# A change to a kernel

A Trainium2 kernel in Tile for eight cores. Each change is traced through the code before it is run; then its result is given, and at the end why.

## The inputs

From the reference program:

~~~python
kernel_name = 'mk_adj_preln_d2_adj_r2_6ce142'
_drawn_inputs = setup_float32
def setup_float32(seed: int=0):
    np.random.seed(seed)
    _w = jnp.asarray
    def _rec_inputs():
        import jax
        import jax.numpy as jnp
        _gk = jax.random.key(0)
        x = -0.0002928 + 1 * jax.random.normal(jax.random.fold_in(_gk, 1), (4096, 256), jnp.float32)
        _w = (1.0 + jnp.arange(4096, dtype=jnp.float32)) ** (-0.5)
        _w = _w / _w.mean()
        _pij = jnp.clip(0.000488281 * _w[:, None] * _w[None, :], 0.0, 1.0)
        _a = jax.random.uniform(jax.random.fold_in(_gk, 2), (4096, 4096)) < _pij
        _af = _a.astype(jnp.float32)
        adj = _af
        return (x, adj)
    x, adj = _rec_inputs()
    def _L0_gnn_setup():
        import jax, jax.numpy as jnp
        import numpy as np
        N = 4096
        D_IN = 256
        HEADS = 8
        DPH = 256 // HEADS
        EDGE_P = 0.01
        key = jax.random.key(0)
        k1, k2, k3 = jax.random.split(key, 3)
        H = jax.random.normal(k1, (N, D_IN), dtype=jnp.float32)
        adj = (jax.random.uniform(k2, (N, N)) < EDGE_P).astype(jnp.float32)
        limit = float(np.sqrt(6.0 / (D_IN + DPH)))
        W = jax.random.uniform(k3, (HEADS, D_IN, DPH), jnp.float32, -limit, limit)
        b = jnp.zeros((HEADS, DPH), jnp.float32)
        return {'H': H, 'adj': adj, 'W': W, 'b': b}
    _L0_gnn_all = _L0_gnn_setup()
    _L0_gnn_in = {k: v for k, v in _L0_gnn_all.items() if k in ('W', 'b')}
    del _L0_gnn_all
    def _L1_gnn_setup():
        import jax, jax.numpy as jnp
        import numpy as np
        N = 4096
        DIN = 256
        DOUT = 256
        key = jax.random.key(0)
        k1, k2, k3 = jax.random.split(key, 3)
        H_in = jax.random.normal(k1, (N, DIN), dtype=jnp.float32)
        u = jax.random.uniform(k2, (N, N), dtype=jnp.float32)
        upper = (u < 0.005).astype(jnp.float32)
        upper = jnp.triu(upper, k=1)
        A = upper + upper.T
        limit = np.sqrt(6.0 / (DIN + DOUT)).astype(np.float32)
        W = jax.random.uniform(k3, (DIN, DOUT), dtype=jnp.float32, minval=-limit, maxval=limit)
        return {'H_in': H_in, 'A': A, 'W': W}
    _L1_gnn_all = _L1_gnn_setup()
    _L1_gnn_in = {k: v for k, v in _L1_gnn_all.items() if k in ('W',)}
    del _L1_gnn_all
    return {'x': x, 'adj': adj, 'L0_gnn_W': _L0_gnn_in['W'], 'L0_gnn_b': _L0_gnn_in['b'], 'L1_gnn_W': _L1_gnn_in['W']}
def setup_float32(seed=0):
    import zlib
    import numpy as np
    out = dict(_drawn_inputs(seed))
    spreads = {'L0_gnn_b': (0.0, 0.1)}
    factors = {}
    for name, (base, spread) in spreads.items():
        noise = np.random.default_rng([zlib.crc32(name.encode()), seed]).standard_normal(out[name].shape)
        drawn = base * np.exp(spread * noise) if base else spread * noise
        out[name] = jnp.asarray(drawn.astype(out[name].dtype))
    for name, factor in factors.items():
        out[name] = (out[name] * factor).astype(out[name].dtype)
    return out
def setup_inputs():
    return {k: jnp.asarray(v).astype(jnp.bfloat16) for k, v in setup_float32(0).items()}
~~~

## The kernel

This version passes the check below.

~~~python
from concourse import bass, mybir
from concourse.masks import make_identity
AF = mybir.ActivationFunctionType
ALU = mybir.AluOpType
ET = mybir.EngineType
ALL = ("core_a", "core_b", "hbm")
NT = 4
NC = 16
D = 256
HW = 272
def input_shard_spec():
    return {"x": (ALL, None), "adj": (ALL, None)}
def kernel(tc, ins, outs):
    nc = tc.nc
    bf = mybir.dt.bfloat16
    f32 = mybir.dt.float32
    x, adj = ins["x"], ins["adj"]
    W0, b0, W1 = ins["L0_gnn_W"], ins["L0_gnn_b"], ins["L1_gnn_W"]
    out = outs[0]
    groups = [list(range(8))]
    with (
        tc.sbuf_pool(name="sb", bufs=1) as sb,
        tc.sbuf_pool(name="wk", bufs=2) as wk,
        tc.psum_pool(name="tp", bufs=2) as tpp,
        tc.psum_pool(name="mm", bufs=2) as mmp,
        tc.psum_pool(name="l1", bufs=1) as l1p,
    ):
        xo = [sb.tile([128, D], bf, name=f"xo{t}") for t in range(NT)]
        an = [sb.tile([128, 4, 1024], bf, name=f"an{t}") for t in range(NT)]
        H = [sb.tile([128, 8, HW], bf, name=f"H{t}") for t in range(NT)]
        G = [sb.tile([128, 8, D], bf, name=f"G{t}") for t in range(NT)]
        O = [sb.tile([128, 8, D], bf, name=f"O{t}") for t in range(NT - 1)]
        O3 = [sb.tile([128, 8, D // 2], bf, name=f"O3{i}") for i in range(2)]
        adjT = [sb.tile([128, NC, 128], f32, name=f"adjT{t}") for t in range(NT)]
        x1 = [sb.tile([128, D], f32, name=f"x1_{t}") for t in range(NT)]
        xb = [sb.tile([128, D], f32, name=f"xb{t}") for t in range(NT)]
        g = [sb.tile([128, D], bf, name=f"g_{t}") for t in range(NT)]
        dinv = [sb.tile([128, 1], f32, name=f"dinv{t}") for t in range(NT)]
        w0 = sb.tile([128, 2, 8, 32], bf, name="w0")
        w1 = sb.tile([128, 2, D], bf, name="w1")
        bb = sb.tile([128, D], bf, name="bb")
        eps = sb.tile([128, 1], f32, name="eps")
        warm = sb.tile([128, 1], f32, name="warm")
        idb = sb.tile([128, 128], bf, name="idb")
        w0v = w0[:].rearrange("k c h e -> k c (h e)")
        def load_x(eng, t):
            eng.dma_start(out=xo[t][:], in_=x[t * 128 : (t + 1) * 128, :])
        def load_adj(t):
            for q in range(4):
                r0 = t * 128 + q * 32
                nc.sync.dma_start(
                    out=an[t][:, q], in_=adj[r0 : r0 + 32, :].rearrange("i (p m) -> p i m", p=4)
                )
        def flip(t, q):
            src = an[t][:, q].bitcast(f32).rearrange("k (b t j c) -> k t c b j", b=2, t=4, j=16)
            nc.vector.transpose(out=adjT[t][:, :, 32 * q : 32 * q + 32], in_=src)
        def lhs(t, s):
            return adjT[t][:, s // 2].bitcast(bf).rearrange("k (n e) -> k n e", e=2)[:, :, s % 2]
        with (
            tc.collective(
                replica_groups=groups,
                shared_outs=[h[:, :, :D] for h in H] + [a[:] for a in G + O + O3],
                sems=13,
            ) as cc,
            tc.manual_schedule(
                engines={ET.PE, ET.DVE, ET.Activation, ET.Pool, ET.SP}
            ),
        ):
            nsem = [0]
            def gather(dst, src):
                sem = cc.sems[nsem[0]]
                nsem[0] += 1
                inc = cc.remote_dma_broadcast_einops(
                    dst, src, remote_sem=sem, repeat="R (j s) f -> S (R j) s f", sizes={"j": 16}
                )
                cc.wait_inc(sem, inc, acquire=[dst])
            nc.vector.memset(eps[:], 1e-5)
            load_x(nc.sync, 0)
            load_x(nc.sync, 1)
            load_x(nc.scalar, 2)
            load_x(nc.scalar, 3)
            nc.scalar.activation(out=warm[:], in_=eps[:], func=AF.Sqrt)
            load_adj(0)
            load_adj(1)
            for c in range(2):
                nc.sync.dma_start(
                    out=w0[:, c], in_=W0[:, c * 128 : (c + 1) * 128, :].rearrange("h k e -> k h e")
                )
            nc.sync.dma_start(out=bb[:], in_=b0[:, :].flatten().partition_broadcast(128))
            load_adj(2)
            nc.sync.dma_start(out=w1[:], in_=W1[:, :].rearrange("(c k) d -> k c d", c=2))
            load_adj(3)
            for t in range(NT):
                nc.gpsimd.memset(H[t][:, :, D : D + 1], 1.0)
            make_identity(nc, idb[:])
            st0 = [sb.tile([128, 6], f32, name=f"st0_{t}") for t in range(NT)]
            mv0 = [sb.tile([128, 2], f32, name=f"mv0_{t}") for t in range(NT)]
            sc0 = [sb.tile([128, 1], f32, name=f"sc0_{t}") for t in range(NT)]
            hc = [sb.tile([128, D], f32, name=f"hc{t}") for t in range(NT)]
            hn = [sb.tile([128, D], bf, name=f"hn{t}") for t in range(NT)]
            def stats(t):
                nc.vector.bn_stats(out=st0[t][:], in_=xo[t][:])
                nc.vector.bn_aggr(out=mv0[t][:], in_=st0[t][:])
                nc.scalar.activation(out=sc0[t][:], in_=mv0[t][:, 1:2], func=AF.Sqrt, bias=eps[:])
            def norm(t):
                nc.vector.tensor_scalar(
                    out=hc[t][:], in0=xo[t][:], scalar1=mv0[t][:, 0:1], scalar2=0.0, op0=ALU.subtract, op1=ALU.max
                )
                nc.vector.reciprocal(out=sc0[t][:], in_=sc0[t][:])
                nc.vector.tensor_scalar(
                    out=hn[t][:], in0=hc[t][:], scalar1=sc0[t][:], scalar2=None, op0=ALU.mult
                )
                gather(H[t][:, :, :D], hn[t][:])
            stats(0)
            norm(0)
            stats(1)
            norm(1)
            stats(2)
            norm(2)
            stats(3)
            norm(3)
            for t in range(NT):
                nc.gpsimd.tensor_tensor(out=xb[t][:], in0=xo[t][:], in1=bb[:], op=ALU.add)
            for t in range(2):
                for q in range(4):
                    flip(t, q)
            later = []
            count = [0]
            def run_due():
                while later and later[0][0] <= count[0]:
                    later.pop(0)[1]()
            def step(fn):
                fn()
                count[0] += 1
                run_due()
            def at(delay, fn):
                later.append((count[0] + delay, fn))
                later.sort(key=lambda e: e[0])
            acc0 = {}
            def unit0(t, k):
                if k == 0:
                    acc0[t] = mmp.tile([128, 512], f32, tag="mm", name=f"acc0_{t}")
                for s in range(8):
                    step(
                        lambda: nc.tensor.matmul(
                            acc0[t][:, : D + 1], lhs(t, 8 * k + s), H[k][:, s, : D + 1],
                            start=(k == 0 and s == 0), stop=(k == 3 and s == 7),
                        )
                    )
                if k == 3:
                    end0(t)
            def end0(t):
                acc = acc0[t]
                ah = wk.tile([128, D], bf, name="ah")
                mv = wk.tile([128, 2], f32, name="mv")
                st = wk.tile([128, 6], f32, name="st")
                sc = wk.tile([128, 2], f32, name="sc")
                ahT = wk.tile([128, 2, 128], bf, name="ahT")
                h1 = wk.tile([128, D], bf, name="h1")
                h1T = wk.tile([128, 2, 128], bf, name="h1T")
                nc.scalar.copy(out=ah[:], in_=acc[:, :D])
                nc.scalar.activation(out=sc[:, 0:1], in_=acc[:, D : D + 1], func=AF.Sqrt, bias=1.0)
                def turn(src, dst):
                    p = tpp.tile([128, 2, 128], bf, tag="tp", name="turn")
                    for c in range(2):
                        nc.tensor.transpose(p[:, c], src[:, c * 128 : (c + 1) * 128], idb[:])
                    nc.scalar.copy(out=dst[:], in_=p[:])
                def m1():
                    up = tpp.tile([128, D], f32, tag="tp", name="up")
                    for c in range(2):
                        nc.tensor.matmul(up[:], ahT[:, c], w0v[:, c], start=c == 0, stop=c == 1)
                    nc.vector.reciprocal(out=dinv[t][:], in_=sc[:, 0:1])
                    nc.vector.tensor_tensor(out=x1[t][:], in0=up[:], in1=xb[t][:], op=ALU.add)
                    nc.vector.bn_stats(out=st[:], in_=x1[t][:])
                    nc.vector.bn_aggr(out=mv[:], in_=st[:])
                    nc.vector.tensor_scalar(
                        out=h1[:], in0=x1[t][:], scalar1=mv[:, 0:1], scalar2=0.0, op0=ALU.subtract, op1=ALU.max
                    )
                    nc.scalar.activation(out=sc[:, 1:2], in_=mv[:, 1:2], func=AF.Sqrt, bias=eps[:])
                def m2():
                    gp = tpp.tile([128, D], f32, tag="tp", name="gp")
                    for c in range(2):
                        nc.tensor.matmul(gp[:], h1T[:, c], w1[:, c], start=c == 0, stop=c == 1)
                    nc.vector.tensor_tensor(out=sc[:, 1:2], in0=sc[:, 0:1], in1=sc[:, 1:2], op=ALU.mult)
                    nc.vector.reciprocal(out=sc[:, 1:2], in_=sc[:, 1:2])
                    nc.vector.tensor_scalar(
                        out=g[t][:], in0=gp[:], scalar1=sc[:, 1:2], scalar2=None, op0=ALU.mult
                    )
                    gather(G[t][:], g[t][:])
                at(4, lambda: turn(ah, ahT))
                at(9, m1)
                at(24, lambda: turn(h1, h1T))
                at(29, m2)
            acc1 = [l1p.tile([128, 512], f32, name=f"acc1_{t}") for t in range(NT)]
            def unit1(t, k, c0=0, c1=D):
                for s in range(8):
                    step(
                        lambda: nc.tensor.matmul(
                            acc1[t][:, c0:c1], lhs(t, 8 * k + s), G[k][:, s, c0:c1],
                            start=(k == 0 and s == 0), stop=False,
                        )
                    )
            def end1(t, dst, c0=0, c1=D):
                w = c1 - c0
                nc.tensor.matmul(acc1[t][:, c0:c1], idb[:], g[t][:, c0:c1], start=False, stop=True)
                y = wk.tile([128, w], f32, name="y")
                o = sb.tile([128, w], bf, name=f"o{t}_{c0}")
                nc.scalar.activation(out=y[:], in_=acc1[t][:, c0:c1], func=AF.Relu, scale=dinv[t][:])
                nc.vector.tensor_tensor(out=o[:], in0=y[:], in1=x1[t][:, c0:c1], op=ALU.add)
                gather(dst[:], o[:])
                ov = out[:, :].rearrange("(r t j s) d -> t r j s d", r=8, t=4, j=16)[t]
                if w == D:
                    nc.sync.dma_start(out=ov.rearrange("r j s d -> r j (s d)"), in_=dst[:])
                else:
                    ov = out[:, :].rearrange("(r t j s) d -> t r j s d", r=8, t=4, j=16)[t]
                    for r in range(8):
                        nc.sync.dma_start(out=ov[r, :, :, c0:c1], in_=dst[16 * r : 16 * r + 16])
            for t, k in ((0, 0), (0, 1), (0, 2), (1, 0), (1, 1), (1, 2)):
                unit0(t, k)
            for q in range(4):
                flip(2, q)
            unit0(0, 3)
            unit0(1, 3)
            unit0(2, 0)
            for q in range(4):
                flip(3, q)
            for k in range(1, 4):
                unit0(2, k)
            for k in range(4):
                unit0(3, k)
            for t in range(2):
                for k in range(3):
                    unit1(t, k)
            for t in range(2):
                unit1(t, 3)
                end1(t, O[t])
            for k in range(4):
                unit1(2, k)
            end1(2, O[2])
            for i in range(2):
                for k in range(4):
                    unit1(3, k, 128 * i, 128 * i + 128)
                end1(3, O3[i], 128 * i, 128 * i + 128)
~~~

## The check

Each version is built for the chip and then run in the instruction-level simulator with its race detector on. The run must end, and the outputs must be finite and agree with the reference within bounds. A version can fail by a data race, a semaphore race, a deadlock, NaN or inf, wrong values, a read of memory that it has not written, or a refusal by the build. The simulator fills memory that was never written with NaN and refuses most reads of bytes that still belong to an earlier tile. Tile gives a tile its slot at its first write; tiles of one tag take their slots in the order in which the code first writes them, while other ready work may be reordered; a deadlock over slots is found when the kernel is built.

## Change 1, to the kernel above

~~~diff
--- before.py
+++ after.py
@@ -31,6 +31,7 @@
         G = [sb.tile([128, 8, D], bf, name=f"G{t}") for t in range(NT)]
         O = [sb.tile([128, 8, D], bf, name=f"O{t}") for t in range(NT - 1)]
         O3 = [sb.tile([128, 8, D // 2], bf, name=f"O3{i}") for i in range(2)]
+        zz = sb.tile([128, D], bf, name="zz")
         adjT = [sb.tile([128, NC, 128], f32, name=f"adjT{t}") for t in range(NT)]
         x1 = [sb.tile([128, D], f32, name=f"x1_{t}") for t in range(NT)]
         xb = [sb.tile([128, D], f32, name=f"xb{t}") for t in range(NT)]
@@ -39,18 +40,22 @@
         w0 = sb.tile([128, 2, 8, 32], bf, name="w0")
         w1 = sb.tile([128, 2, D], bf, name="w1")
         bb = sb.tile([128, D], bf, name="bb")
-        eps = sb.tile([128, 1], f32, name="eps")
-        warm = sb.tile([128, 1], f32, name="warm")
         idb = sb.tile([128, 128], bf, name="idb")
         w0v = w0[:].rearrange("k c h e -> k c (h e)")
-        def load_x(eng, t):
-            eng.dma_start(out=xo[t][:], in_=x[t * 128 : (t + 1) * 128, :])
-        def load_adj(t):
-            for q in range(4):
-                r0 = t * 128 + q * 32
-                nc.sync.dma_start(
-                    out=an[t][:, q], in_=adj[r0 : r0 + 32, :].rearrange("i (p m) -> p i m", p=4)
-                )
+        def load_x(t):
+            nc.sync.dma_start(out=xo[t][:], in_=x[t * 128 : (t + 1) * 128, :])
+        def load_adj(t, q):
+            r0 = t * 128 + q * 32
+            return nc.sync.dma_start(
+                out=an[t][:, q], in_=adj[r0 : r0 + 32, :].rearrange("i (p m) -> i p m", p=4)
+            )
+        def after(load, trigger):
+            tc.add_manual_dep(
+                load.ins,
+                trigger.ins.name,
+                mybir.DependencyInfo(mybir.DependencyClass.Sync, mybir.DependencyReason.DATA),
+                reason="the load follows the broadcast",
+            )
         def flip(t, q):
             src = an[t][:, q].bitcast(f32).rearrange("k (b t j c) -> k t c b j", b=2, t=4, j=16)
             nc.vector.transpose(out=adjT[t][:, :, 32 * q : 32 * q + 32], in_=src)
@@ -67,29 +72,21 @@
             ),
         ):
             nsem = [0]
-            def gather(dst, src):
+            def gather(dst, src, pattern="R (j s) f -> S (R j) s f", sizes={"j": 16}):
                 sem = cc.sems[nsem[0]]
                 nsem[0] += 1
-                inc = cc.remote_dma_broadcast_einops(
-                    dst, src, remote_sem=sem, repeat="R (j s) f -> S (R j) s f", sizes={"j": 16}
-                )
+                inc = cc.remote_dma_broadcast_einops(dst, src, remote_sem=sem, repeat=pattern, sizes=sizes)
                 cc.wait_inc(sem, inc, acquire=[dst])
-            nc.vector.memset(eps[:], 1e-5)
-            load_x(nc.sync, 0)
-            load_x(nc.sync, 1)
-            load_x(nc.scalar, 2)
-            load_x(nc.scalar, 3)
-            nc.scalar.activation(out=warm[:], in_=eps[:], func=AF.Sqrt)
-            load_adj(0)
-            load_adj(1)
-            for c in range(2):
-                nc.sync.dma_start(
-                    out=w0[:, c], in_=W0[:, c * 128 : (c + 1) * 128, :].rearrange("h k e -> k h e")
-                )
-            nc.sync.dma_start(out=bb[:], in_=b0[:, :].flatten().partition_broadcast(128))
-            load_adj(2)
-            nc.sync.dma_start(out=w1[:], in_=W1[:, :].rearrange("(c k) d -> k c d", c=2))
-            load_adj(3)
+                return cc.last_trigger
+            nc.gpsimd.memset(zz[:], 0.0)
+            load_x(0)
+            load_adj(0, 0)
+            load_adj(0, 1)
+            load_x(1)
+            load_adj(0, 2)
+            load_adj(0, 3)
+            load_x(2)
+            load_x(3)
             for t in range(NT):
                 nc.gpsimd.memset(H[t][:, :, D : D + 1], 1.0)
             make_identity(nc, idb[:])
@@ -98,32 +95,47 @@
             sc0 = [sb.tile([128, 1], f32, name=f"sc0_{t}") for t in range(NT)]
             hc = [sb.tile([128, D], f32, name=f"hc{t}") for t in range(NT)]
             hn = [sb.tile([128, D], bf, name=f"hn{t}") for t in range(NT)]
-            def stats(t):
+            def norm(t):
                 nc.vector.bn_stats(out=st0[t][:], in_=xo[t][:])
                 nc.vector.bn_aggr(out=mv0[t][:], in_=st0[t][:])
-                nc.scalar.activation(out=sc0[t][:], in_=mv0[t][:, 1:2], func=AF.Sqrt, bias=eps[:])
-            def norm(t):
                 nc.vector.tensor_scalar(
                     out=hc[t][:], in0=xo[t][:], scalar1=mv0[t][:, 0:1], scalar2=0.0, op0=ALU.subtract, op1=ALU.max
                 )
-                nc.vector.reciprocal(out=sc0[t][:], in_=sc0[t][:])
+                nc.gpsimd.tensor_scalar(
+                    out=sc0[t][:], in0=mv0[t][:, 1:2], scalar1=1e-5, scalar2=-0.5, op0=ALU.add, op1=ALU.pow
+                )
                 nc.vector.tensor_scalar(
                     out=hn[t][:], in0=hc[t][:], scalar1=sc0[t][:], scalar2=None, op0=ALU.mult
                 )
-                gather(H[t][:, :, :D], hn[t][:])
-            stats(0)
+                return gather(H[t][:, :, :D], hn[t][:])
             norm(0)
-            stats(1)
-            norm(1)
-            stats(2)
+            flip(0, 0)
+            flip(0, 1)
+            sent = norm(1)
+            after(load_adj(1, 0), sent)
+            for q in range(1, 4):
+                load_adj(1, q)
+            flip(0, 2)
+            flip(0, 3)
             norm(2)
-            stats(3)
-            norm(3)
+            sent = norm(3)
+            after(load_adj(2, 0), sent)
+            for q in range(1, 4):
+                load_adj(2, q)
+            for c in range(2):
+                nc.sync.dma_start(
+                    out=w0[:, c], in_=W0[:, c * 128 : (c + 1) * 128, :].rearrange("h k e -> k h e")
+                )
+            nc.sync.dma_start(out=bb[:], in_=b0[:, :].flatten().partition_broadcast(128))
+            for q in range(4):
+                load_adj(3, q)
+            nc.sync.dma_start(out=w1[:], in_=W1[:, :].rearrange("(c k) d -> k c d", c=2))
             for t in range(NT):
                 nc.gpsimd.tensor_tensor(out=xb[t][:], in0=xo[t][:], in1=bb[:], op=ALU.add)
-            for t in range(2):
-                for q in range(4):
-                    flip(t, q)
+            for q in range(4):
+                flip(1, q)
+            for q in range(4):
+                flip(2, q)
             later = []
             count = [0]
             def run_due():
@@ -137,29 +149,32 @@
                 later.append((count[0] + delay, fn))
                 later.sort(key=lambda e: e[0])
             acc0 = {}
-            def unit0(t, k):
-                if k == 0:
+            acc1 = [l1p.tile([128, 512], f32, name=f"acc1_{t}") for t in range(NT)]
+            def keep_warm(n):
+                for _ in range(n):
+                    nc.tensor.matmul(acc1[3][:, :D], zz[:, :128], zz[:], start=True, stop=True)
+            def unit0(t, k, first, last):
+                if first:
                     acc0[t] = mmp.tile([128, 512], f32, tag="mm", name=f"acc0_{t}")
                 for s in range(8):
                     step(
                         lambda: nc.tensor.matmul(
                             acc0[t][:, : D + 1], lhs(t, 8 * k + s), H[k][:, s, : D + 1],
-                            start=(k == 0 and s == 0), stop=(k == 3 and s == 7),
+                            start=(first and s == 0), stop=(last and s == 7),
                         )
                     )
-                if k == 3:
-                    end0(t)
-            def end0(t):
+            def end0(t, d):
                 acc = acc0[t]
                 ah = wk.tile([128, D], bf, name="ah")
                 mv = wk.tile([128, 2], f32, name="mv")
                 st = wk.tile([128, 6], f32, name="st")
-                sc = wk.tile([128, 2], f32, name="sc")
+                sc = wk.tile([128, 1], f32, name="sc")
                 ahT = wk.tile([128, 2, 128], bf, name="ahT")
                 h1 = wk.tile([128, D], bf, name="h1")
                 h1T = wk.tile([128, 2, 128], bf, name="h1T")
+                deg = wk.tile([128, 1], f32, name="deg")
                 nc.scalar.copy(out=ah[:], in_=acc[:, :D])
-                nc.scalar.activation(out=sc[:, 0:1], in_=acc[:, D : D + 1], func=AF.Sqrt, bias=1.0)
+                nc.scalar.copy(out=deg[:], in_=acc[:, D : D + 1])
                 def turn(src, dst):
                     p = tpp.tile([128, 2, 128], bf, tag="tp", name="turn")
                     for c in range(2):
@@ -169,29 +184,31 @@
                     up = tpp.tile([128, D], f32, tag="tp", name="up")
                     for c in range(2):
                         nc.tensor.matmul(up[:], ahT[:, c], w0v[:, c], start=c == 0, stop=c == 1)
-                    nc.vector.reciprocal(out=dinv[t][:], in_=sc[:, 0:1])
                     nc.vector.tensor_tensor(out=x1[t][:], in0=up[:], in1=xb[t][:], op=ALU.add)
                     nc.vector.bn_stats(out=st[:], in_=x1[t][:])
                     nc.vector.bn_aggr(out=mv[:], in_=st[:])
                     nc.vector.tensor_scalar(
                         out=h1[:], in0=x1[t][:], scalar1=mv[:, 0:1], scalar2=0.0, op0=ALU.subtract, op1=ALU.max
                     )
-                    nc.scalar.activation(out=sc[:, 1:2], in_=mv[:, 1:2], func=AF.Sqrt, bias=eps[:])
+                    nc.gpsimd.tensor_scalar(
+                        out=dinv[t][:], in0=deg[:], scalar1=1.0, scalar2=-0.5, op0=ALU.add, op1=ALU.pow
+                    )
+                    nc.gpsimd.tensor_scalar(
+                        out=sc[:], in0=mv[:, 1:2], scalar1=1e-5, scalar2=-0.5, op0=ALU.add, op1=ALU.pow
+                    )
+                    nc.vector.tensor_tensor(out=sc[:], in0=sc[:], in1=dinv[t][:], op=ALU.mult)
                 def m2():
                     gp = tpp.tile([128, D], f32, tag="tp", name="gp")
                     for c in range(2):
                         nc.tensor.matmul(gp[:], h1T[:, c], w1[:, c], start=c == 0, stop=c == 1)
-                    nc.vector.tensor_tensor(out=sc[:, 1:2], in0=sc[:, 0:1], in1=sc[:, 1:2], op=ALU.mult)
-                    nc.vector.reciprocal(out=sc[:, 1:2], in_=sc[:, 1:2])
                     nc.vector.tensor_scalar(
-                        out=g[t][:], in0=gp[:], scalar1=sc[:, 1:2], scalar2=None, op0=ALU.mult
+                        out=g[t][:], in0=gp[:], scalar1=sc[:], scalar2=None, op0=ALU.mult
                     )
                     gather(G[t][:], g[t][:])
-                at(4, lambda: turn(ah, ahT))
-                at(9, m1)
-                at(24, lambda: turn(h1, h1T))
-                at(29, m2)
-            acc1 = [l1p.tile([128, 512], f32, name=f"acc1_{t}") for t in range(NT)]
+                at(d[0], lambda: turn(ah, ahT))
+                at(d[1], m1)
+                at(d[2], lambda: turn(h1, h1T))
+                at(d[3], m2)
             def unit1(t, k, c0=0, c1=D):
                 for s in range(8):
                     step(
@@ -207,27 +224,35 @@
                 o = sb.tile([128, w], bf, name=f"o{t}_{c0}")
                 nc.scalar.activation(out=y[:], in_=acc1[t][:, c0:c1], func=AF.Relu, scale=dinv[t][:])
                 nc.vector.tensor_tensor(out=o[:], in0=y[:], in1=x1[t][:, c0:c1], op=ALU.add)
-                gather(dst[:], o[:])
-                ov = out[:, :].rearrange("(r t j s) d -> t r j s d", r=8, t=4, j=16)[t]
                 if w == D:
-                    nc.sync.dma_start(out=ov.rearrange("r j s d -> r j (s d)"), in_=dst[:])
+                    gather(dst[:], o[:])
+                    ov = out[:, :].rearrange("(r t j s) d -> t r j (s d)", r=8, t=4, j=16)[t]
                 else:
-                    ov = out[:, :].rearrange("(r t j s) d -> t r j s d", r=8, t=4, j=16)[t]
-                    for r in range(8):
-                        nc.sync.dma_start(out=ov[r, :, :, c0:c1], in_=dst[16 * r : 16 * r + 16])
-            for t, k in ((0, 0), (0, 1), (0, 2), (1, 0), (1, 1), (1, 2)):
-                unit0(t, k)
-            for q in range(4):
-                flip(2, q)
-            unit0(0, 3)
-            unit0(1, 3)
-            unit0(2, 0)
-            for q in range(4):
-                flip(3, q)
-            for k in range(1, 4):
-                unit0(2, k)
+                    gather(dst[:], o[:], "R p f -> S p R f", {})
+                    ov = out[:, :].rearrange("(r t p) d -> t p r d", r=8, t=4)[t][:, :, c0:c1]
+                nc.sync.dma_start(out=ov, in_=dst[:])
+            near, far = (5, 10, 28, 33), (8, 14, 34, 39)
+            keep_warm(30)
+            unit0(0, 0, True, False)
+            unit0(0, 1, False, False)
+            keep_warm(12)
+            unit0(1, 0, True, False)
+            unit0(1, 1, False, False)
+            unit0(0, 2, False, False)
+            unit0(1, 2, False, False)
+            unit0(0, 3, False, True)
+            end0(0, far)
+            unit0(1, 3, False, True)
+            end0(1, (8, 22, 42, 47))
             for k in range(4):
-                unit0(3, k)
+                unit0(2, k, k == 0, k == 3)
+                if k == 1:
+                    for q in range(4):
+                        flip(3, q)
+            end0(2, near)
+            for k in range(4):
+                unit0(3, k, k == 0, k == 3)
+            end0(3, near)
             for t in range(2):
                 for k in range(3):
                     unit1(t, k)
~~~

### Trace

1. Hunks in order.
   - New tile `zz`, [128,256] bf16, 512 B per partition. `eps` and `warm` go away.
   - `load_x` is only on SP. `load_adj(t, q)` loads one quarter and its pattern changes from `-> p i m` to `-> i p m`. New helper `after`.
   - `gather` gains `pattern` and `sizes`, and returns `cc.last_trigger`.
   - The initial loads are re-ordered. `zz` is set by `nc.gpsimd.memset`.
   - `norm` absorbs `stats`; the square root and reciprocal become a Pool `add`/`pow`.
   - Flips interleave with norms, and loads of adj 1 and 2 follow triggers.
   - `acc1` is allocated earlier. `keep_warm` writes `acc1[3]`. `unit0` takes `first`/`last`.
   - `end0` takes delays; `sc` shrinks to [128,1]; tag `deg` is new in `wk`.
   - `end1` uses pattern `R p f -> S p R f` for the O3 halves and one store each.
   - The main order of units changes.

2. Space and removed names. `zz` and two `deg` slots add little, and PSUM is still tp 2 + mm 2 + acc1 4 = 8 banks. Every use of `eps[:]` as a bias is deleted along with the tile: in `stats`, in `m1` and in the warm-up activation. The remaining activation, `AF.Relu` with `scale=dinv[t][:]`, needs neither tile. No dangling name is left.

3. `load_adj` layout. The destination is `an[t][:, q]`, 128 partitions of 1024 bf16. The source is 32 rows of 4096. Previously `i (p m) -> p i m` gave [4, 32, 1024], so walking both sides in order puts row i, piece p at partition 32p + i. Now `i (p m) -> i p m` gives [32, 4, 1024], so row i, piece p goes to partition 4i + p. The element counts match (131072), so nothing about the size stands out. Question: does a consumer of `an` change to match?

4. The consumer `flip` is unchanged: `rearrange("k (b t j c) -> k t c b j", b=2, t=4, j=16)` with a transpose into `adjT[t][:, :, 32 * q : 32 * q + 32]`. The Trainium skill's VectorE page says its transpose works on independent 32×32 blocks. Therefore partition 32B + u of `an` becomes column 32q + u in output partitions 32B..32B+31, and the block index B never changes.
   - Free index: 512 fp32 pairs split as b·256 + t·64 + j·4 + c, so m = 512b + 128t + 8j + s with s = 2c + e.
   - The source column is 1024p + m, that is, core R = 2p + b, tile t, row 8j + s.
   - H from `R (j s) f -> S (R j) s f` has that row at partition 16R + j = 32p + 16b + j. So the flip's block must be B = p, and its column must be u = i.

5. Trips with the new layout, q = 0.
   - i = 0, p = 0: partition 0, block 0, column 0. Right.
   - i = 0, p = 1: partition 1, block 0, column 1. It should be block 1, column 0. Entries for nodes 1024..2047 are now multiplied by H partitions 0..31, which hold cores 0 and 1, and they are credited to output row 1.
   - i = 8, p = 0: partition 32, block 1, column 0. It should be block 0, column 8.
   - i = 31, p = 3: partition 127, block 3, column 31. Right.
   Nearly every entry is misplaced. `lhs` still indexes `adjT[t][:, s // 2]` as before, and `unit0` and `unit1` still pair it with `H[k][:, s]` and `G[k][:, s]`. Nothing downstream undoes the permutation. Both the sums and the degree column are wrong, yet finite.

6. Could the difference hide within bounds? The adjacency entries are drawn independently with weights falling along both axes, so a scrambled row has other neighbours and another degree. The aggregate passes through `w0v` into `x1`, which is added directly to the output. The error is of the order of the signal.

7. Remaining values. The Pool operation `(mv + 1e-5) ** -0.5` replaces sqrt and reciprocal; `sc * dinv` equals the old reciprocal of the product. All its operands are in SBUF: `deg` is first copied out of PSUM by `nc.scalar.copy`, which respects the rule in the Trainium skill's PSUM page that GpSimd cannot touch PSUM. The skill does not say which ALU ops Pool accepts.

8. `keep_warm`. It writes `acc1[3][:, :D]` with `start=True`, in a bank of its own, so its clears do not reach the open group in `acc0[0]`. `unit1(3, 0, ...)` later starts afresh with `start=True` and overwrites it. `zz` is written by Pool before its first read, with Tile supplying the wait.

9. Delays and slots. Counts: unit0(0,3) ends at 56, giving t=0 events at 64, 70, 90, 95. unit0(1,3) ends at 64, giving 72, 86, 106, 111. unit0(2) ends at 96, giving 101, 106, 124, 129; unit0(3) ends at 128, giving 133, 138, 156, 161.
   - The third `ah` and `deg` are written at 96, after their slot-0 readers at 64 and 70. The third `sc` is written at 106, after its last reader at 95.
   - At 106 two events tie; the stable sort puts `turn(h1, h1T)` of t=1 before m1 of t=2, and their slots differ. The fourth `sc`, at 138, follows 111.
   - `unit1(0,0)` starts at 128 with G0 sent at 95; `unit1(0,2)` starts at 144 with G2 sent at 129; `unit1(0,3)` starts at 176 with G3 sent at 161. No cycle appears.

10. Loads and semaphores. `after(load_adj(1, 0), sent)` needs norm(1), whose `load_x(1)` precedes it on SP. norm(3) needs x3, and the intervening flips of t=0 need loads already issued. `xb` on Pool waits for `bb`, which follows the trigger of norm(3), earlier in the code. Gathers total 4 + 4 + 3 + 2 = 13 = `sems=13`. How `last_trigger` behaves is not printed.

11. O3. The destination [128, 8, 128] holds [p, R, f]. The store view `(r t p) d -> t p r d` at t=3, columns c0:c1, is also [128, 8, 128], row r·512 + 384 + p. Source and store agree.

12. Weighing. The one certain fault is the load pattern of steps 3 to 5, met on every schedule and silent. Pool `pow` and the manual dependency are the only unseen points, and nothing printed counts against them. The forecast is a run that ends with finite outputs far from the reference.

Verdict before the run: it gives wrong values (chance of passing: 4 in 100).

### Result

The version was refused by the build.

~~~text
AssertionError: tensor_scalar on nc.gpsimd: op0=add and op1=pow must each be one of bypass, add, subtract, mult, max, min, is_equal, is_gt, is_ge, is_le, is_lt, the Pool engine's TENSOR_SCALAR op set (neuron-cc: NCC_IXCG966 "Instruction engine check failed (Pool)"; a bit-vector op pair is a Vector-engine-only form there, NCC_IBIR766). not_equal and the bit-vector ops run on nc.vector.tensor_scalar; divide, pow, mod and abs_max on neither engine's tensor_scalar
~~~

## Trying a fix

The message refuses `nc.gpsimd.tensor_scalar` with `op0=add` and `op1=pow`: `pow` is outside the Pool set, and is allowed on neither engine's `tensor_scalar`. Change 1 writes that pair three times, for `sc0[t]` in `norm` and for `dinv[t]` and `sc` in `m1`. Step 7 left the accepted ops open. Moving the calls to `nc.vector` would be refused too, so a repair has to supply the inverse root otherwise: `AF.Sqrt` on ScalarE, then `nc.vector.reciprocal`, as the passing kernel did. That form brings `eps` back as the bias; `deg` takes the bias 1.0. The build stopped before the fault of steps 3 to 5 could show: row i, piece p lands on partition 4i + p, while `flip` needs 32p + i. The pattern `p i m` mends that line.

~~~diff
--- before.py
+++ after.py
@@ -41,4 +41,5 @@
         w1 = sb.tile([128, 2, D], bf, name="w1")
         bb = sb.tile([128, D], bf, name="bb")
+        eps = sb.tile([128, 1], f32, name="eps")
         idb = sb.tile([128, 128], bf, name="idb")
         w0v = w0[:].rearrange("k c h e -> k c (h e)")
@@ -48,5 +49,5 @@
             r0 = t * 128 + q * 32
             return nc.sync.dma_start(
-                out=an[t][:, q], in_=adj[r0 : r0 + 32, :].rearrange("i (p m) -> i p m", p=4)
+                out=an[t][:, q], in_=adj[r0 : r0 + 32, :].rearrange("i (p m) -> p i m", p=4)
             )
         def after(load, trigger):
@@ -79,4 +80,5 @@
                 cc.wait_inc(sem, inc, acquire=[dst])
                 return cc.last_trigger
+            nc.vector.memset(eps[:], 1e-5)
             nc.gpsimd.memset(zz[:], 0.0)
             load_x(0)
@@ -102,7 +104,6 @@
                     out=hc[t][:], in0=xo[t][:], scalar1=mv0[t][:, 0:1], scalar2=0.0, op0=ALU.subtract, op1=ALU.max
                 )
-                nc.gpsimd.tensor_scalar(
-                    out=sc0[t][:], in0=mv0[t][:, 1:2], scalar1=1e-5, scalar2=-0.5, op0=ALU.add, op1=ALU.pow
-                )
+                nc.scalar.activation(out=sc0[t][:], in_=mv0[t][:, 1:2], func=AF.Sqrt, bias=eps[:])
+                nc.vector.reciprocal(out=sc0[t][:], in_=sc0[t][:])
                 nc.vector.tensor_scalar(
                     out=hn[t][:], in0=hc[t][:], scalar1=sc0[t][:], scalar2=None, op0=ALU.mult
@@ -191,10 +192,8 @@
                         out=h1[:], in0=x1[t][:], scalar1=mv[:, 0:1], scalar2=0.0, op0=ALU.subtract, op1=ALU.max
                     )
-                    nc.gpsimd.tensor_scalar(
-                        out=dinv[t][:], in0=deg[:], scalar1=1.0, scalar2=-0.5, op0=ALU.add, op1=ALU.pow
-                    )
-                    nc.gpsimd.tensor_scalar(
-                        out=sc[:], in0=mv[:, 1:2], scalar1=1e-5, scalar2=-0.5, op0=ALU.add, op1=ALU.pow
-                    )
+                    nc.scalar.activation(out=dinv[t][:], in_=deg[:], func=AF.Sqrt, bias=1.0)
+                    nc.vector.reciprocal(out=dinv[t][:], in_=dinv[t][:])
+                    nc.scalar.activation(out=sc[:], in_=mv[:, 1:2], func=AF.Sqrt, bias=eps[:])
+                    nc.vector.reciprocal(out=sc[:], in_=sc[:])
                     nc.vector.tensor_tensor(out=sc[:], in0=sc[:], in1=dinv[t][:], op=ALU.mult)
                 def m2():
~~~

No `pow` remains, and every substituted call has a form that the passing kernel used. `eps` holds four bytes per partition and is set before its first read. The in-place reciprocals follow their square roots in code order, so they close no cycle. The restored load order fits the unchanged `flip`. The risk left is in what the build never reached: `cc.last_trigger`, the direction of the manual dependency and the new O3 pattern. A pass is likely. Chance of passing: 81 in 100.

The patched version was refused by the build.

~~~text
(StreamTranspose: I-207)Source Kernel "test_kernel:timed_kernel"File "kernel.py",line 62 [INTERNAL_ERROR] [NCC_IXCG824] StreamTranspose src pattern num_elem must be 1 - Please open a support ticket at https:/issues/new. You may also be able to obtain more information using the 'XLA_IR_DEBUG' and 'XLA_HLO_DEBUG' environment variables.
~~~

### A second try, on top of the first

The first fault is gone: no `tensor_scalar` message returns, and another refusal that it hid now shows. Line 62 is the `nc.vector.transpose` of `flip`, and the StreamTranspose source pattern has a `num_elem` that must be 1. `src` has four free dims that no step lets merge: t (64, 4), c (1, 4), b (256, 2) and j (4, 16), as step and count in fp32 elements. The message names no dim; likely the outermost, fourth count is meant. The passing kernel has the same line, so likely change 1 altered how this instruction is encoded, by its new place between the norms; nothing printed settles that. A repair that needs no such answer supplies a shorter pattern. A split over t leaves c, b and j. A split over b would cut the 32-element blocks.

~~~diff
--- before.py
+++ after.py
@@ -60,5 +60,8 @@
         def flip(t, q):
             src = an[t][:, q].bitcast(f32).rearrange("k (b t j c) -> k t c b j", b=2, t=4, j=16)
-            nc.vector.transpose(out=adjT[t][:, :, 32 * q : 32 * q + 32], in_=src)
+            for u in range(4):
+                nc.vector.transpose(
+                    out=adjT[t][:, 4 * u : 4 * u + 4, 32 * q : 32 * q + 32], in_=src[:, u]
+                )
         def lhs(t, s):
             return adjT[t][:, s // 2].bitcast(bf).rearrange("k (n e) -> k n e", e=2)[:, :, s % 2]
~~~

Each transpose now reads three free dims, 4 by 2 by 16, and writes 4 by 32, so a fourth count can only be 1. Slice u fills indices 4u to 4u + 3 of `adjT`, the order that `lhs` reads. The 16 flips become 64 instructions of the same total size, with no new tile. The risks are that the rule concerns another dim, and that the manual dependency or the O3 pattern, still unseen by a run, fails next. Chance of passing: 70 in 100.

The patched version passed the check.

The patched version passed the check and was not run on a chip. The patch cures both refusals for the check and restores the load order, which no run tested alone. It gives up the Pool form of the three inverse roots and turns one transpose per flip into four. The second cause guessed at a condition that no printed line gives, and "needs no such answer" is false: a rule on another count could still have refused the split. The passing run does not show which count it was, nor that the place between the norms mattered.

## Why change 1 failed

The rule comes from the first message: each of the two ops of a Pool `tensor_scalar` must belong to that engine's listed set, whatever the operands, shapes and schedule. Before the change the inverse roots were not computed on Pool, whose printed `nc.gpsimd` compute calls were memsets and a `tensor_tensor` add.

The second rule comes from the second message: a StreamTranspose source pattern must have the count 1 where the build asks for it. Neither message nor code says which count, or when the rule applies. Four free dims alone do not settle it, since the kernel before the change has the same `flip` and passes. What the runs bear out is narrower: with the source cut to three free dims, the build accepts it.

On a chip. The build refuses this version, so no program exists and nothing reaches a chip.

The trace in hindsight. Step 7 reached the line of the first refusal and left Pool's ops open. It checked memory placement and arithmetic only, and step 12 then took `pow` as acceptable because nothing printed counted against it. The diff showed the ground for doubt: `op1=ALU.pow` on `nc.gpsimd` was a new op on a new engine, in place of a ScalarE square root and a VectorE reciprocal. Knowing Pool's op set settles it from that line.

Step 12 also ranked wrongly. A build refusal precedes any numbers, so the layout fault could not be met first. Its claim that Pool `pow` and the manual dependency are the only unseen points is false as well: the new `gather` pattern for the O3 halves had not been built or run either, and the second refusal fell on the transpose in `flip`, which the step does not list.

The second refusal falls on a line that the change left alone and that had passed. Step 4 read it for its indices, and nothing printed let a reader foresee the refusal.

Steps 3 to 6 recount correctly. The wrong values that they predict were not run, because the patched version restores `"i (p m) -> p i m"`. The delay counts of step 9 also recount correctly. Step 2 has a small slip: the warm-up activation took `eps[:]` as `in_`, not as a bias. Its finding that no dangling name is left still holds.

To carry over. When a change moves arithmetic to Pool's `tensor_scalar`, check each of `op0` and `op1` against the set that engine accepts; `pow` is in neither Pool's nor the Vector engine's `tensor_scalar` set, by this message.
